# A change to a kernel

A Trainium2 kernel in raw Bass. Each change is traced through the code before it is run; then its result is given, and at the end why.

## The inputs

From the reference program:

~~~python
kernel_name = 'mk_flamingo_gated_d1_seqx_r8_868bf6'
~~~

The reference program's inputs, by name, type and shape:

~~~text
x: float32 [4, 256, 256]
ctx_512: float32 [4, 256, 64]
g_xattn: float32 [1]
g_ffn: float32 [1]
L0_xattn_W_k: float32 [64, 64]
L0_xattn_b_k: float32 [64]
L0_xattn_ln_gamma: float32 [256]
L0_xattn_ln_beta: float32 [256]
L0_ffn_router_w: float32 [256, 8]
L0_ffn_w1: float32 [8, 256, 1024]
L0_ffn_w2: float32 [8, 512, 256]
L0_ffn_w_gate: float32 [256, 1024]
L0_ffn_w_up: float32 [256, 1024]
L0_ffn_w_down: float32 [1024, 256]
~~~

## The kernel

This version passes the check below. Parts that the changes do not touch are left out, as marked.

~~~python
import concourse.bass as bass
from concourse import mybir
from contextlib import ExitStack
def gated_attention_moe(nc, x, xT, ctxT, wkT, bk, gamma, beta, g_att, g_ffn, rw, w1, w2, wg, wu, wd, out):
    f32 = mybir.dt.float32
    i32 = mybir.dt.int32
    u32 = mybir.dt.uint32
    f16 = mybir.dt.float16
    bf16 = mybir.dt.bfloat16
    ALU = mybir.AluOpType
    ACT = mybir.ActivationFunctionType
    AX = mybir.AxisListType
    P = 128
    T, D = x.shape
    NT = T // P
    HT = NT // 2
    KC = D // P
    C = ctxT.shape[0]
    NBATCH = 4
    TB = T // NBATCH
    E = rw.shape[1]
    TOPK = 2
    F2 = w1.shape[2]
    F = F2 // 2
    FC = F // P
    SI = wg.shape[1]
    SC = SI // P
    NB = (TOPK * T + E * (P - 1)) // P
    SCALE = float(D) ** -0.5
    LN_EPS, SIM_EPS = 1e-5, 1e-6
    MAGIC = float(0x5F3759DF)
    H_SCALE = 2.0 ** 11
    LOW = 2.0 ** 11
    EXP = float(2 ** 23)
    x_t = x.rearrange("(t p) d -> p t d", p=P)
    out_t = out[0:T, :].rearrange("(t p) d -> p t d", p=P)
    h_dram = nc.dram_tensor("h_rows", (T + P, D), f32).ap()
    h_t = h_dram[0:T, :].rearrange("(t p) d -> p t d", p=P)
    ctx = ExitStack()
    with ctx:
        def sb(name, shape, dt=f32):
            return ctx.enter_context(nc.sbuf_tensor(name, shape, dt))
        def sem(name):
            return ctx.enter_context(nc.semaphore(name))
        bank = [ctx.enter_context(nc.psum_tensor(f"bank{i}", [P, 512], f32)) for i in range(8)]
# ... lines 46 to 59 left out
        wd_sb = sb("wd_sb", [P, SC, D])
        N1, N2 = KC * F2, FC * D
        stage = sb("stage", [P, 2, N1 + N2])
        w1h = sb("w1h", [P, E, KC, F2], f16)
        w1l = sb("w1l", [P, E, KC, F2], f16)
        w2h = sb("w2h", [P, E, FC, D], f16)
        w2l = sb("w2l", [P, E, FC, D], f16)
        NS = KC * SI
# ... lines 68 to 71 left out
        before = sb("before", [P, P], bf16)
# ... lines 73 to 141 left out
        sumsq = sb("sumsq", [P, 2, E])
# ... lines 143 to 157 left out
        xTl = [half[:, (2 * i + 1) * D:(2 * i + 2) * D] for i in range(3)]
        flat = stage[:, :, :].rearrange("p a n -> p (a n)")
        ysb = [flat[:, i * D:(i + 1) * D] for i in range(3)]
        yhi = [flat[:, (3 + i) * D:(4 + i) * D] for i in range(3)]
# ... lines 162 to 165 left out
        raw1_in = [sem(f"raw1_in{i}") for i in range(2)]
        raw2_in = [sem(f"raw2_in{i}") for i in range(2)]
        consts, pool_step, ones_row, warm_ready = sem("consts"), sem("pool_step"), sem("ones_row"), sem("warm_ready")
        dve_step = sem("dve_step")
        ctxc_ready, kvT_done, kvc_done, kvT_ready, kvc_ready = (sem(n) for n in ("ctxc_ready", "kvT_done", "kvc_done", "kvT_ready", "kvc_ready"))
        oT_done, oT_ready, sim_done, rs_ready, zc_ready, zn_ready = (sem(n) for n in ("oT_done", "oT_ready", "sim_done", "rs_ready", "zc_ready", "zn_ready"))
        x1_ready = sem("x1_ready")
        tanh_ready, max_ready, exp_ready, rh_ready, h_ready, h_out = (sem(n) for n in ("tanh_ready", "max_ready", "exp_ready", "rh_ready", "h_ready", "h_out"))
        hT_done, hT_ready, logit_done, dlt_ready, edlt_ready = (sem(n) for n in ("hT_done", "hT_ready", "logit_done", "dlt_ready", "edlt_ready"))
        picks_ready, pre_done, load_ready, tab_done, rows_ready, factors_ready = (sem(n) for n in ("picks_ready", "pre_done", "load_ready", "tab_done", "rows_ready", "factors_ready"))
        sup_done, ssilu_ready, sact_ready, sdown_done, sum_ready, sum_out = (sem(n) for n in ("sup_done", "ssilu_ready", "sact_ready", "sdown_done", "sum_ready", "sum_out"))
        sq1_ready, norm1_done, scale1_ready, high1_ready, low1_ready = (sem(n) for n in ("sq1_ready", "norm1_done", "scale1_ready", "high1_ready", "low1_ready"))
        sq2_ready, norm2_done, scale2_ready, high2_ready, low2_ready = (sem(n) for n in ("sq2_ready", "norm2_done", "scale2_ready", "high2_ready", "low2_ready"))
        scaled2_ready = sem("scaled2_ready")
        sqs_ready, norms_done, scales_ready, scaleds_ready, highs_ready, lows_ready = (
            sem(n) for n in ("sqs_ready", "norms_done", "scales_ready", "scaleds_ready", "highs_ready", "lows_ready"))
        hTh_ready, hTl_ready = sem("hTh_ready"), sem("hTl_ready")
        xg_in = [sem(f"xg_in{i}") for i in range(3)]
        xT_done, xh_ready, xl_ready, gate_done, up_done, silu_ready, act_ready = (
            sem(n) for n in ("xgT_done", "xh_ready", "xl_ready", "gate_done", "up_done", "silu_ready", "act_ready"))
        aT_done, ah_ready, al_ready, y_done, yhi_ready, y_ready, y_added = (
            sem(n) for n in ("aT_done", "ah_ready", "al_ready", "y_done", "yhi_ready", "y_ready", "y_added"))
        SIM_BANK = (0, 1, 5, 7)
        G_BANK, U_BANK, Y_BANK = (0, 1), (2, 7), (3, 4)
        YB_BANK = (3, 4, 7)
        def sim_of(t):
            return bank[SIM_BANK[t // 2]][:, (t % 2) * D:(t % 2 + 1) * D]
        SLOTS = []
        for hf in range(2):
            SLOTS += [("up", hf, c) for c in range(SC)] + [("down", hf, t) for t in range(HT)]
        BASE = (1, 4, 7, 9, 12, 15, 18, 20)
        def prepare(k, *what):
            for lead, step in what:
                for e in range(E):
                    if BASE[e] - lead == k:
                        step(e)
        block = ctx.enter_context(nc.Block())
        @block.sync
        def _(sp):
            def raw1(e):
                sp.dma_start(stage[:, e % 2, 0:N1].rearrange("p (k f) -> p k f", k=KC),
                             w1[e].rearrange("(k p) f -> p k f", p=P)).then_inc(raw1_in[e % 2], 16)
            def raw2(e):
                sp.dma_start(stage[:, e % 2, N1:].rearrange("p (c d) -> p c d", c=FC),
                             w2[e].rearrange("(c p) d -> p c d", p=P)).then_inc(raw2_in[e % 2], 16)
            sp.dma_start(ctx_sb[0:C, :], ctxT).then_inc(ctx_in, 16)
            sp.dma_start(wk_sb[0:C, :], wkT).then_inc(wk_in, 16)
            sp.dma_start(wk_sb[C:C + 1, :], bk.rearrange("(a n) -> a n", a=1)).then_inc(wk_in, 16)
            sp.dma_start(xT_sb[:, :, :], xT.rearrange("(k p) t -> p k t", p=P)).then_inc(xT_in, 16)
            sp.dma_start(x_sb[:, :, :], x_t).then_inc(x_in, 16)
            sp.dma_start(gates[:, 0:1], g_att.partition_broadcast(P)).then_inc(gate_in, 16)
            sp.dma_start(gates[:, 1:2], g_ffn.partition_broadcast(P)).then_inc(gate_in, 16)
            sp.dma_start(gam_sb, gamma.partition_broadcast(P)).then_inc(gate_in, 16)
            sp.dma_start(bet_sb, beta.partition_broadcast(P)).then_inc(gate_in, 16)
            sp.dma_start(rw_sb[:, :, :], rw.rearrange("(k p) e -> p k e", p=P)).then_inc(gate_in, 16)
            sp.dma_start(raws[:, 0:NS].rearrange("p (k f) -> p k f", k=KC), wg.rearrange("(k p) f -> p k f", p=P)).then_inc(wg_in, 16)
            sp.dma_start(raws[:, NS:].rearrange("p (k f) -> p k f", k=KC), wu.rearrange("(k p) f -> p k f", p=P)).then_inc(wu_in, 16)
            raw1(0)
            raw2(0)
            raw1(1)
            raw2(1)
# ... lines 227 to 245 left out
        def _(pool):
# ... lines 247 to 267 left out
            def wide(scale, n):
                return scale.to_broadcast([P, n])
# ... lines 270 to 277 left out
            def gather(b):
                pool.indirect_dma_start(out=xg[b % 3], out_offset=None, in_=h_dram,
                                        in_offset=bass.IndirectOffsetOnAxis(ap=rows[:, b:b + 1], axis=0)
                                        ).then_inc(xg_in[b % 3], 16)
            for e in range(E):
                pool.wait_ge(scale2_ready, e + 1)
                pool.tensor_tensor(stage[:, e % 2, N1:], stage[:, e % 2, N1:], wide(wscale[:, 1, e:e + 1], N2), ALU.mult).then_inc(scaled2_ready, 1)
                pool.wait_ge(high2_ready, e + 1)
                pool.tensor_tensor(w2l[:, e, :, :].rearrange("p c d -> p (c d)"), stage[:, e % 2, N1:],
                                   w2h[:, e, :, :].rearrange("p c d -> p (c d)"), ALU.subtract).then_inc(low2_ready, 1)
                if e == E - 3:
                    pool.wait_ge(h_out, 48)
# ... lines 290 to 303 left out
        def _(dve):
            steps_done = [0]
            def link(ins, between=()):
                steps_done[0] += 1
                ins.then_inc(dve_step, 1)
                if between:
                    between.pop(0)()
                dve.wait_ge(dve_step, steps_done[0])
            def mark(ins):
                steps_done[0] += 1
                ins.then_inc(dve_step, 1)
            def rsqrt(to, v, a, b, between=()):
                y, p, q = r_y[:, a:b], r_p[:, a:b], r_q[:, a:b]
                link(dve.tensor_scalar(y.bitcast(i32), v.bitcast(i32), 1, None, ALU.logical_shift_right), between)
                link(dve.tensor_scalar(y.bitcast(i32), y.bitcast(i32), -1.0, MAGIC, ALU.mult, ALU.add), between)
                for n in range(3):
                    link(dve.tensor_tensor(p, y, y, ALU.mult), between)
                    link(dve.scalar_tensor_tensor(q, p, -0.5, v, ALU.mult, ALU.mult), between)
                    link(dve.scalar_tensor_tensor(to if n == 2 else y, q, 1.5, y, ALU.add, ALU.mult), between)
            def scale_of(e, m, norm_done, scale_ready):
                dve.wait_ge(norm_done, e + 1)
                link(dve.tensor_scalar(nexp_i[:, m, e:e + 1], bank[6][:, m * E + e:m * E + e + 1].bitcast(i32), 24, None, ALU.logical_shift_right))
                dve.tensor_copy(nexp[:, m, e:e + 1], nexp_i[:, m, e:e + 1])
                dve.tensor_scalar(wscale[:, m, e:e + 1].bitcast(i32), nexp_i[:, m, e:e + 1], -EXP, 204.0 * EXP,
                                  ALU.mult, ALU.add).then_inc(scale_ready, 1)
            def scale1_of(e):
                scale_of(e, 0, norm1_done, scale1_ready)
            def scale2_of(e):
                scale_of(e, 1, norm2_done, scale2_ready)
            def low1_of(e):
                dve.wait_ge(high1_ready, e + 1)
                dve.scalar_tensor_tensor(w1l[:, e, :, :].rearrange("p k f -> p (k f)"), stage[:, e % 2, 0:N1], wscale[:, 0, e:e + 1],
                                         w1h[:, e, :, :].rearrange("p k f -> p (k f)"), ALU.mult, ALU.subtract).then_inc(low1_ready, 1)
            def shared_exponent(m):
                def run():
                    dve.wait_ge(norms_done, m + 1)
                    mark(dve.tensor_scalar(nexp_s[:, m:m + 1], bank[6][:, 2 * E + m:2 * E + m + 1].bitcast(i32), 24, None, ALU.logical_shift_right))
                return run
            def shared_scale(m):
                def run():
                    dve.tensor_scalar(wscale_s[:, m:m + 1].bitcast(i32), nexp_s[:, m:m + 1], -EXP, 204.0 * EXP, ALU.mult, ALU.add).then_inc(scales_ready, 1)
                    dve.tensor_scalar(up_f[:, m:m + 1].bitcast(i32), nexp_s[:, m:m + 1], 39.0, EXP, ALU.add, ALU.mult)
                return run
            dve.memset(warm[:, :], 0.0).then_inc(warm_ready, 1)
            dve.wait_ge(ctx_in, 16)
            link(dve.tensor_reduce(cmean[:, :], ctx_sb[0:C, :].rearrange("c (b j) -> c b j", b=NBATCH), AX.X, ALU.add))
            link(dve.tensor_scalar(cmean[:, :], cmean[:, :], -1.0 / TB, None, ALU.mult))
            for b in range(NBATCH):
                last = dve.tensor_scalar(ctxc_sb[:, b * TB:(b + 1) * TB], ctx_sb[0:C, b * TB:(b + 1) * TB],
                                         cmean[:, b:b + 1], None, ALU.add)
            last.then_inc(ctxc_ready, 1)
            dve.wait_ge(x_in, 16)
            for t in range(NT):
                last = dve.bn_stats(stats[:, t, :], x_sb[:, t, :])
            link(last)
            for t in range(NT):
                last = dve.bn_aggr(mvx[:, t, :], stats[:, t, :])
            link(last)
            link(dve.tensor_scalar(var[:, :], mvx[:, :, 1], LN_EPS, None, ALU.add))
            rsqrt(rx[:, :], var[:, :], 0, NT)
            link(dve.tensor_scalar(rx[:, :], rx[:, :], SCALE, None, ALU.mult))
            def sim_stats(t):
                def run():
                    if t % 2 == 0:
                        dve.wait_ge(sim_done, t // 2 + 1)
                    mark(dve.bn_stats(stats[:, t, :], sim_of(t)))
                return run
            def centred(t):
                return lambda: dve.scalar_tensor_tensor(z_sb[:, t, :], sim_of(t), mvs[:, t, 0:1], gam_sb,
                                                        ALU.subtract, ALU.mult).then_inc(zc_ready, 1)
            def sim_factor(a, b, between):
                for t in range(a, b):
                    last = dve.bn_aggr(mvs[:, t, :], stats[:, t, :])
                link(last)
                link(dve.tensor_tensor(var[:, a:b], rx[:, a:b], rx[:, a:b], ALU.mult), between)
                link(dve.tensor_tensor(var[:, a:b], var[:, a:b], mvs[:, a:b, 1], ALU.mult), between)
                link(dve.tensor_scalar(var[:, a:b], var[:, a:b], SIM_EPS, None, ALU.add), between)
                rsqrt(rs[:, a:b], var[:, a:b], a, b, between)
                dve.scalar_tensor_tensor(rs[:, a:b], rs[:, a:b], -1.0, rx[:, a:b], ALU.mult, ALU.mult).then_inc(rs_ready, 1)
            def largest(t):
                def run():
                    dve.wait_ge(zn_ready, t + 1)
                    dve.tensor_tensor_reduce(out=z_sb[:, t, :], in0=z_sb[:, t, :], in1=bet_sb, scale=1.0, scalar=3.0e38,
                                             op0=ALU.add, op1=ALU.min, accum_out=nmax[:, t:t + 1]).then_inc(max_ready, 1)
                return run
            def weights(a, b, between=()):
                dve.wait_ge(exp_ready, b)
                link(dve.reciprocal(einv[:, a:b], esum[:, a:b]), between)
                link(dve.tensor_scalar(einv[:, a:b], einv[:, a:b], tanhs[:, 0:1], None, ALU.mult), between)
            def attended(t):
                return lambda: dve.scalar_tensor_tensor(x_sb[:, t, :], z_sb[:, t, :], einv[:, t:t + 1], x_sb[:, t, :],
                                                        ALU.mult, ALU.add).then_inc(x1_ready, 1)
            def stats_of(t):
                def run():
                    dve.wait_ge(x1_ready, t + 1)
                    mark(dve.bn_stats(stats[:, t, :], x_sb[:, t, :]))
                return run
            def norm_factor(a, b, between):
                for t in range(a, b):
                    last = dve.bn_aggr(mvh[:, t, :], stats[:, t, :])
                link(last)
                link(dve.tensor_scalar(var[:, a:b], mvh[:, a:b, 1], LN_EPS, None, ALU.add), between)
                rsqrt(rh[:, a:b], var[:, a:b], a, b, between)
                dve.scalar_tensor_tensor(offh[:, a:b], rh[:, a:b], -1.0, mvh[:, a:b, 0], ALU.mult, ALU.mult).then_inc(rh_ready, 1)
            def settle():
                dve.wait_ge(dve_step, steps_done[0])
            dve.wait_ge(gate_in, 80)
            link(dve.tensor_scalar(bet_sb, bet_sb, -1.0, None, ALU.mult))
            for t in range(HT):
                sim_stats(t)()
            shared_exponent(0)()
            settle()
            shared_scale(0)()
            between = [centred(t) for t in range(HT)] + [sim_stats(t) for t in range(HT, NT)] + [shared_exponent(1), shared_scale(1)]
            sim_factor(0, HT, between)
            assert not between
            settle()
            between = [centred(t) for t in range(HT, NT)] + [largest(t) for t in range(HT)]
            sim_factor(HT, NT, between)
            assert not between
            weights(0, HT)
            for t in range(HT):
                attended(t)()
            for t in range(HT):
                stats_of(t)()
            settle()
            between = [largest(t) for t in range(HT, NT)]
            norm_factor(0, HT, between)
            assert not between
            scale1_of(0)
            weights(HT, NT)
            for t in range(HT, NT):
                attended(t)()
            def hT_low(hf):
                for k in range(KC):
                    dve.wait_ge(hTh_ready, hf * KC + k + 1)
                    dve.scalar_tensor_tensor(hTl[:, k, hf * 512:(hf + 1) * 512], bank[(5, 4)[k]][:, :], H_SCALE,
                                             hTh[:, k, hf * 512:(hf + 1) * 512], ALU.mult, ALU.subtract).then_inc(hTl_ready, 1)
            for t in range(HT, NT):
                stats_of(t)()
            settle()
            hT_low(0)
            norm_factor(HT, NT, [])
            def top_two():
                dve.wait_ge(logit_done, 2)
                link(dve.tensor_copy(logit[:, :, :].rearrange("p t e -> p (t e)"), bank[3][:, 0:NT * E]))
                for t in range(NT):
                    last = dve.max(top[:, t, :], logit[:, t, :])
                link(last)
                dve.tensor_tensor(dlt[:, :], top[:, :, 1], top[:, :, 0], ALU.subtract).then_inc(dlt_ready, 1)
            def pick():
                for t in range(NT):
                    last = dve.max_index(topi[:, t, :], top[:, t, :], logit[:, t, :])
                link(last)
                link(dve.tensor_copy(idxf[:, :, :], topi[:, :, 0:TOPK].rearrange("p t k -> p k t")))
                link(dve.tensor_tensor(hot_e[:, :, :, :].rearrange("p k t e -> p (k t) e"),
                                       iota_e[:, :].unsqueeze(1).to_broadcast([P, TOPK * NT, E]),
                                       idxf[:, :, :].rearrange("p k t -> p (k t)").unsqueeze(2).to_broadcast([P, TOPK * NT, E]),
                                       ALU.is_equal))
                dve.memset(picks[:, NT, :], 0.0)
                dve.tensor_tensor(picks[:, 0:NT, :], hot_e[:, 0, :, :], hot_e[:, 1, :, :], ALU.add).then_inc(picks_ready, 1)
            def scores():
                dve.wait_ge(edlt_ready, 1)
                link(dve.tensor_scalar(score[:, 0, :], edlt[:, :], 1.0, None, ALU.add))
                link(dve.reciprocal(score[:, 0, :], score[:, 0, :]))
                link(dve.tensor_scalar(score[:, 0, :], score[:, 0, :], tanhs[:, 1:2], None, ALU.mult))
                link(dve.tensor_tensor(score[:, 1, :], score[:, 0, :], edlt[:, :], ALU.mult))
            def starts():
                dve.wait_ge(pre_done, 1)
                link(dve.tensor_copy(pre[:, :, :].rearrange("p t e -> p (t e)"), bank[5][:, 0:(NT + 1) * E]))
                link(dve.tensor_tensor(over[:, :, :], pre[:, NT, :].unsqueeze(2).to_broadcast([P, E, NT]), steps[:, :, :], ALU.is_gt))
                link(dve.tensor_reduce(nblk[:, :], over[:, :, :], AX.X, ALU.add))
                link(dve.tensor_tensor(cum[:, :, :], upto[:, :, :], nblk[:, :].unsqueeze(1).to_broadcast([P, E, E]), ALU.mult))
                link(dve.tensor_reduce(bend[:, :], cum[:, :, :], AX.X, ALU.add))
                link(dve.tensor_tensor(sstart[:, :], bend[:, :], nblk[:, :], ALU.subtract))
                link(dve.tensor_scalar(sstart[:, :], sstart[:, :], float(P), None, ALU.mult))
                link(dve.tensor_tensor(pre[:, 0:NT, :], pre[:, 0:NT, :], sstart[:, :].unsqueeze(1).to_broadcast([P, NT, E]), ALU.add))
            def slots():
                for k in range(TOPK):
                    last = dve.tensor_tensor(slotp[:, k, :, :], hot_e[:, k, :, :], pre[:, 0:NT, :], ALU.mult)
                link(last)
                link(dve.tensor_reduce(slotf[:, :], slotp[:, :, :, :].rearrange("p k t e -> p (k t) e"), AX.X, ALU.add))
                link(dve.tensor_copy(sloti[:, :], slotf[:, :]))
                dve.tensor_scalar(posi[:, 0, :], sloti[:, :], P.bit_length() - 1, None, ALU.logical_shift_right)
                link(dve.tensor_scalar(posi[:, 1, :], sloti[:, :], P - 1, None, ALU.bitwise_and))
                link(dve.tensor_copy(posf[:, :, :], posi[:, :, :]))
            def loads():
                dve.wait_ge(h_out, 48)
                link(dve.tensor_tensor(hot_b[:, :, :], iota_b[:, :].unsqueeze(1).to_broadcast([P, TOPK * NT, NB]),
                                       posf[:, 0, :].unsqueeze(2).to_broadcast([P, TOPK * NT, NB]), ALU.is_equal))
                for k in range(TOPK):
                    dve.tensor_tensor(load[:, k * NT:(k + 1) * NT, 0, :], hot_b[:, k * NT:(k + 1) * NT, :],
                                      back_of[:, :].unsqueeze(2).to_broadcast([P, NT, NB]), ALU.mult)
                dve.tensor_tensor(load[:, :, 1, :], hot_b[:, :, :],
                                  score[:, :, :].rearrange("p k t -> p (k t)").unsqueeze(2).to_broadcast([P, TOPK * NT, NB]), ALU.mult)
            def places():
                dve.tensor_tensor(hot_j, iota_j[:, :].unsqueeze(1).to_broadcast([P, TOPK * NT, P]),
                                  posf[:, 1, :].unsqueeze(2).to_broadcast([P, TOPK * NT, P]), ALU.is_equal).then_inc(load_ready, 1)
            def block_experts():
                link(dve.tensor_tensor(bge[:, :, :], iota_b[:, :].unsqueeze(2).to_broadcast([P, NB, E]),
                                       bend[:, :].unsqueeze(1).to_broadcast([P, NB, E]), ALU.is_ge))
                link(dve.tensor_reduce(bexp[:, :], bge[:, :, :], AX.X, ALU.add))
                link(dve.tensor_scalar(bexp[:, :], bexp[:, :], float(E - 1), None, ALU.min))
                link(dve.tensor_copy(bexpi[:, :], bexp[:, :]))
                link(dve.tensor_tensor(bge[:, :, :], iota_e[:, :].unsqueeze(1).to_broadcast([P, NB, E]),
                                       bexp[:, :].unsqueeze(2).to_broadcast([P, NB, E]), ALU.is_equal))
            def slot_rows():
                dve.wait_ge(tab_done, 1)
                link(dve.tensor_copy(tab[:, :, :].rearrange("p a b -> p (a b)"), bank[5][:, 0:2 * NB]))
                link(dve.tensor_scalar(padrow[:, :], tab[:, 0, :], 0.0, row_of[:, 0:1], ALU.is_equal, ALU.mult))
                link(dve.tensor_tensor(padrow[:, :], padrow[:, :], tab[:, 0, :], ALU.subtract))
                dve.tensor_scalar(rows[:, :], padrow[:, :], float(T), None, ALU.add).then_inc(rows_ready, 1)
            def factors():
                for m in range(2):
                    link(dve.tensor_tensor(bnm[:, :, :], bge[:, :, :], nexp[:, m, :].unsqueeze(1).to_broadcast([P, NB, E]), ALU.mult))
                    link(dve.tensor_reduce(bnx[:, m, :], bnm[:, :, :], AX.X, ALU.add))
                dve.tensor_scalar(silu_f[:, :].bitcast(i32), bnx[:, 0, :], 39.0, EXP, ALU.add, ALU.mult)
                dve.tensor_scalar(act_f[:, :].bitcast(i32), bnx[:, 0, :], -EXP, 181.0 * EXP, ALU.mult, ALU.add)
                link(dve.scalar_tensor_tensor(y_x[:, :], bnx[:, 0, :], 2.0, bnx[:, 1, :], ALU.mult, ALU.add))
                link(dve.tensor_scalar(y_x[:, :], y_x[:, :], -81.0, 0.0, ALU.add, ALU.max))
                link(dve.tensor_scalar(y_f[:, :].bitcast(i32), y_x[:, :], 254.0, EXP, ALU.min, ALU.mult))
                link(dve.tensor_tensor(y_f[:, :], y_f[:, :], tab[:, 1, :], ALU.mult))
                dve.tensor_scalar(y_fl[:, :], y_f[:, :], 1.0 / LOW, None, ALU.mult).then_inc(factors_ready, 1)
            def x_low(i, s):
                dve.wait_ge(xh_ready, i + 1)
                dve.scalar_tensor_tensor(xTl[s], bank[5][:, 0:D], H_SCALE, xTh[s], ALU.mult, ALU.subtract).then_inc(xl_ready, 1)
            routing = {3: [top_two], 4: [pick], 6: [starts, slots], 7: [scores, loads], 8: [places], 9: [block_experts], 11: [slot_rows], 22: [factors]}
            n_up = n_down = 0
            for s, (kind, hf, c) in enumerate(SLOTS):
                if kind == "up":
                    dve.wait_ge(ssilu_ready, n_up + 1)
                    dve.scalar_tensor_tensor(saT[:, c, :], bank[U_BANK[n_up % 2]][:, :], up_f[:, 1:2], sgs[n_up % 2],
                                             ALU.mult, ALU.mult).then_inc(sact_ready, 1)
                    n_up += 1
                else:
                    dve.wait_ge(sdown_done, n_down + 1)
                    dve.scalar_tensor_tensor(x_sb[:, n_down, :], bank[Y_BANK[n_down % 2]][:, 0:D], tanhs[:, 1:2], x_sb[:, n_down, :],
                                             ALU.mult, ALU.add).then_inc(sum_ready, 1)
                    n_down += 1
                prepare(s, (2, scale1_of), (1, scale2_of), (0, low1_of))
                if s == 1:
                    hT_low(1)
                for stage_ in routing.get(s, []):
                    stage_()
                if s == 21:
                    x_low(0, 0)
                if s == 22:
                    x_low(1, 1)
            def mult(i):
                dve.wait_ge(silu_ready, i + 1)
                dve.wait_ge(up_done, i + 1)
                dve.scalar_tensor_tensor(act[:, :], bank[2][:, :], act_f[:, bass.ds(i, 1)], sg, ALU.mult, ALU.mult).then_inc(act_ready, 1)
            def a_low(i):
                dve.wait_ge(ah_ready, i + 1)
                dve.scalar_tensor_tensor(aTl, aTh, -LOW, bank[6][:, :], ALU.mult, ALU.add).then_inc(al_ready, 1)
            def y_sum(i, s, added):
                dve.wait_ge(yhi_ready, i + 1)
                if added is not None:
                    dve.wait_ge(y_added, added)
                dve.scalar_tensor_tensor(ysb[s], bank[YB_BANK[s]][:, D:2 * D], y_fl[:, bass.ds(i, 1)], yhi[s],
                                         ALU.mult, ALU.add).then_inc(y_ready, 1)
            mult(0)
            for i in range(1, 4):
                a_low(i - 1)
                x_low(i + 1, (i + 1) % 3)
                mult(i)
                y_sum(i - 1, (i - 1) % 3, None)
            with dve.Fori(1, (NB - 2) // 3) as j:
                for u in range(3):
                    i = j * 3 + (u + 1)
                    a_low(i - 1)
                    x_low(i + 1, (u + 2) % 3)
                    mult(i)
                    y_sum(i - 1, u, (i - 3) * 16)
            i = NB - 1
            a_low(i - 1)
            mult(i)
            y_sum(i - 1, (i - 1) % 3, 16 * (i - 3))
            a_low(i)
            y_sum(i, i % 3, 16 * (i - 2))
        @block.scalar
        def _(se):
            def sq1_of(e):
                se.wait_ge(raw1_in[e % 2], 16 * (e // 2 + 1))
                se.activation(w1h[:, e, :, :].rearrange("p k f -> p (k f)"), stage[:, e % 2, 0:N1], ACT.Square,
                              accum_out=sumsq[:, 0, e:e + 1]).then_inc(sq1_ready, 1)
            def sq2_of(e):
                se.wait_ge(raw2_in[e % 2], 16 * (e // 2 + 1))
                se.activation(w2h[:, e, :, :].rearrange("p c d -> p (c d)"), stage[:, e % 2, N1:], ACT.Square,
                              accum_out=sumsq[:, 1, e:e + 1]).then_inc(sq2_ready, 1)
            def high1_of(e):
                se.wait_ge(scale1_ready, e + 1)
                se.activation(w1h[:, e, :, :].rearrange("p k f -> p (k f)"), stage[:, e % 2, 0:N1], ACT.Copy,
                              scale=wscale[:, 0, e:e + 1]).then_inc(high1_ready, 1)
            def high2_of(e):
                se.wait_ge(scaled2_ready, e + 1)
                se.activation(w2h[:, e, :, :].rearrange("p c d -> p (c d)"), stage[:, e % 2, N1:], ACT.Copy).then_inc(high2_ready, 1)
            def shared_square(m):
                se.wait_ge((wg_in, wu_in)[m], 16)
                se.activation(wsh[:, m, :, :].rearrange("p k f -> p (k f)"), raws[:, m * NS:(m + 1) * NS], ACT.Square,
                              accum_out=sumsq_s[:, m:m + 1]).then_inc(sqs_ready, 1)
            def shared_high(m):
                se.wait_ge(scaleds_ready, m + 1)
                se.activation(wsh[:, m, :, :].rearrange("p k f -> p (k f)"), raws[:, m * NS:(m + 1) * NS], ACT.Copy).then_inc(highs_ready, 1)
            se.wait_ge(kvc_done, 1)
            se.activation(kvc_sb[:, :, :].rearrange("p t c -> p (t c)"), bank[2][:, :], ACT.Copy).then_inc(kvc_ready, 1)
            for n in range(2):
                se.wait_ge(kvT_done, n + 1)
                se.activation(kvT_sb[:, n * 512:(n + 1) * 512], bank[n][0:C, :], ACT.Copy).then_inc(kvT_ready, 1)
            for n in range(2):
                se.wait_ge(oT_done, n + 1)
                se.activation(oT_sb[:, n * 512:(n + 1) * 512], bank[3 + n][0:C, :], ACT.Copy).then_inc(oT_ready, 1)
            se.wait_ge(gate_in, 80)
            se.activation(tanhs[:, :], gates[:, :], ACT.Tanh).then_inc(tanh_ready, 1)
            shared_square(0)
            shared_square(1)
            sq1_of(0)
            def scaled(a, b):
                se.wait_ge(rs_ready, a // HT + 1)
                for t in range(a, b):
                    se.wait_ge(zc_ready, t + 1)
                    se.activation(z_sb[:, t, :], z_sb[:, t, :], ACT.Copy, scale=rs[:, t:t + 1]).then_inc(zn_ready, 1)
            def exponentials(a, b):
                for t in range(a, b):
                    se.wait_ge(max_ready, t + 1)
                    se.activation(z_sb[:, t, :], z_sb[:, t, :], ACT.Exp, bias=nmax[:, t:t + 1], scale=-1.0,
                                  accum_out=esum[:, t:t + 1]).then_inc(exp_ready, 1)
            shared_high(0)
            scaled(0, HT)
            exponentials(0, HT)
            shared_high(1)
            scaled(HT, NT)
            exponentials(HT, NT)
            sq2_of(0)
            def normed(hf):
                se.wait_ge(rh_ready, hf + 1)
                for t in range(hf * HT, (hf + 1) * HT):
                    se.activation(h_sb[:, t, :], x_sb[:, t, :], ACT.Identity, bias=offh[:, t:t + 1], scale=rh[:, t:t + 1]).then_inc(h_ready, 1)
            def hT_of(hf):
                for k in range(KC):
                    se.wait_ge(hT_done, hf * KC + k + 1)
                    se.activation(hTh[:, k, hf * 512:(hf + 1) * 512], bank[(5, 4)[k]][:, :], ACT.Copy, scale=H_SCALE).then_inc(hTh_ready, 1)
                for k in range(KC):
                    se.wait_ge(hTl_ready, hf * KC + k + 1)
                    se.activation(hT32[hf][:, k, :], bank[(5, 4)[k]][:, :], ACT.Copy).then_inc(hT_ready, 1)
            def x_high(i, s):
                se.wait_ge(xT_done, i + 1)
                se.activation(xTh[s], bank[5][:, 0:D], ACT.Copy, scale=H_SCALE).then_inc(xh_ready, 1)
            normed(0)
            hT_of(0)
            n_up = 0
            for s, (kind, hf, c) in enumerate(SLOTS):
                if kind == "up":
                    se.wait_ge(sup_done, n_up + 1)
                    if n_up >= 2:
                        se.wait_ge(sact_ready, n_up - 1)
                    se.activation(sgs[n_up % 2], bank[G_BANK[n_up % 2]][:, :], ACT.Silu, scale=up_f[:, 0:1]).then_inc(ssilu_ready, 1)
                    n_up += 1
                if s == 0:
                    normed(1)
                if s == 1:
                    hT_of(1)
                if s == 4:
                    se.wait_ge(dlt_ready, 1)
                    se.activation(edlt[:, :], dlt[:, :], ACT.Exp).then_inc(edlt_ready, 1)
                prepare(s, (-1, high2_of), (1, high1_of), (3, sq1_of), (2, sq2_of))
                if s == 21:
                    x_high(0, 0)
                if s == 22:
                    x_high(1, 1)
            def silu(i):
                se.wait_ge(gate_done, i + 1)
                se.activation(sg, bank[0][:, :], ACT.Silu, scale=silu_f[:, bass.ds(i, 1)]).then_inc(silu_ready, 1)
            def a_high(i):
                se.wait_ge(aT_done, i + 1)
                se.activation(aTh, bank[6][:, :], ACT.Copy, scale=1.0 / LOW).then_inc(ah_ready, 1)
            def y_high(i, s):
                se.wait_ge(y_done, i + 1)
                se.activation(yhi[s], bank[YB_BANK[s]][:, 0:D], ACT.Copy, scale=y_f[:, bass.ds(i, 1)]).then_inc(yhi_ready, 1)
            se.wait_ge(factors_ready, 1)
            silu(0)
            se.wait_ge(low1_ready, E)
            se.wait_ge(low2_ready, E)
            with se.Fori(0, (NB - 2) // 3) as j:
                for u in range(3):
                    i = j * 3 + (u + 1)
                    a_high(i - 1)
                    x_high(i + 1, (u + 2) % 3)
                    silu(i)
                    y_high(i - 1, u)
            a_high(NB - 2)
            silu(NB - 1)
            y_high(NB - 2, (NB - 2) % 3)
            a_high(NB - 1)
            y_high(NB - 1, (NB - 1) % 3)
        @block.tensor
        def _(pe):
            def warm_up(n, b):
                for _ in range(n):
                    pe.matmul(bank[b][:, :], warm[:, 0:P], warm[:, :], start=True, stop=True)
            pe.wait_ge(warm_ready, 1)
            warm_up(12, 7)
            pe.wait_ge(wk_in, 32)
            pe.wait_ge(ctxc_ready, 1)
# ... lines 708 to 731 left out
            for m in range(2):
# ... lines 733 to 735 left out
                pe.matmul(bank[6][:, 2 * E + m:2 * E + m + 1], ones[:, :], sumsq_s[:, m:m + 1], start=True, stop=True).then_inc(norms_done, 1)
            def norm1(e):
                pe.wait_ge(sq1_ready, e + 1)
                pe.wait_ge(scales_ready, 2)
                if e:
                    pe.wait_ge(scale2_ready, e)
                pe.matmul(bank[6][:, e:e + 1], ones[:, :], sumsq[:, 0, e:e + 1], start=True, stop=True).then_inc(norm1_done, 1)
            def norm2(e):
                pe.wait_ge(sq2_ready, e + 1)
                pe.wait_ge(scale1_ready, e + 1)
                pe.matmul(bank[6][:, E + e:E + e + 1], ones[:, :], sumsq[:, 1, e:e + 1], start=True, stop=True).then_inc(norm2_done, 1)
            def router(hf):
                pe.wait_ge(hT_ready, KC * (hf + 1))
                for t in range(HT):
                    tt = hf * HT + t
                    for k in range(KC):
                        last = pe.matmul(bank[3][:, tt * E:(tt + 1) * E], hT32[hf][:, k, t * P:(t + 1) * P], rw_sb[:, k, :],
                                         start=(k == 0), stop=(k == KC - 1))
                last.then_inc(logit_done, 1)
            def trans_h(hf):
                for t in range(HT):
                    if t == 0 and hf:
                        pe.wait_ge(hT_ready, KC)
                    pe.wait_ge(h_ready, hf * HT + t + 1)
                    for k in range(KC):
                        last = pe.transpose(bank[(5, 4)[k]][:, t * P:(t + 1) * P], h_sb[:, hf * HT + t, k * P:(k + 1) * P], ident[:, :])
                        if t == HT - 1:
                            last.then_inc(hT_done, 1)
            def prefix():
                pe.wait_ge(picks_ready, 1)
                NP = (NT + 1) * E
                pe.matmul(bank[5][:, 0:NP], before[:, :], picks[:, :, :].rearrange("p t e -> p (t e)"), start=True, stop=False)
                for t in range(NT):
                    last = pe.matmul(bank[5][:, (t + 1) * E:NP].rearrange("p (t e) -> p t e", e=E), ones_b[:, :],
                                     picks[:, t:t + 1, :].to_broadcast([P, NT - t, E]), start=False, stop=(t == NT - 1))
                last.then_inc(pre_done, 1)
            def table():
                pe.wait_ge(load_ready, 1)
                for n in range(TOPK * NT):
                    last = pe.matmul(bank[5][:, 0:2 * NB], hot_j[:, n, :], load[:, n, :, :].rearrange("p a b -> p (a b)"),
                                     start=(n == 0), stop=(n == TOPK * NT - 1))
                last.then_inc(tab_done, 1)
            def trans_x(i, s, count):
                pe.wait_ge(xg_in[s], count)
                if i is not None:
                    pe.wait_ge(xl_ready, i)
                for k in range(KC):
                    last = pe.transpose(bank[5][:, k * P:(k + 1) * P], xg[s][:, k * P:(k + 1) * P], ident[:, :])
                last.then_inc(xT_done, 1)
            norm1(0)
            pe.wait_ge(exp_ready, HT)
            warm_up(16, 2)
            trans_h(0)
            n_up = n_down = 0
            for s, (kind, hf, c) in enumerate(SLOTS):
                if kind == "up":
                    if n_up >= 2:
                        pe.wait_ge(sact_ready, n_up - 1)
                    if n_up == 0:
                        pe.wait_ge(lows_ready, 2)
                    if n_up in (0, SC):
                        pe.wait_ge(hTl_ready, KC * (hf + 1))
                    cols = slice(hf * 512, (hf + 1) * 512)
                    for m, b in ((0, bank[G_BANK[n_up % 2]]), (1, bank[U_BANK[n_up % 2]])):
                        for k in range(KC):
                            wh_, wl_ = (w_[:, m, k, c * P:(c + 1) * P] for w_ in (wsh, wsl))
                            pe.matmul(b[:, :], wh_, hTh[:, k, cols], start=(k == 0), stop=False)
                            pe.matmul(b[:, :], wh_, hTl[:, k, cols], start=False, stop=False)
                            last = pe.matmul(b[:, :], wl_, hTh[:, k, cols], start=False, stop=(k == KC - 1))
                    last.then_inc(sup_done, 1)
                    n_up += 1
                else:
                    if c == 0:
                        pe.wait_ge(sact_ready, SC * (hf + 1))
                        pe.wait_ge(down_in, 16)
                    if n_down >= 2:
                        pe.wait_ge(sum_ready, n_down - 1)
                    for m in range(SC):
                        last = pe.matmul(bank[Y_BANK[n_down % 2]][:, 0:D], saT[:, m, c * P:(c + 1) * P], wd_sb[:, m, :],
                                         start=(m == 0), stop=(m == SC - 1))
                    last.then_inc(sdown_done, 1)
                    n_down += 1
                if s == 0:
                    router(0)
                if s == 1:
                    trans_h(1)
                if s == 2:
                    router(1)
                if s == 5:
                    prefix()
                if s == 9:
                    table()
                prepare(s, (2, norm1), (1, norm2))
                if s == 20:
                    pe.wait_ge(rows_ready, 1)
                    trans_x(None, 0, 16)
                if s == 21:
                    trans_x(1, 1, 16)
            pe.wait_ge(low1_ready, E)
            pe.wait_ge(sact_ready, 2 * SC)
            def up(i, s, e):
                pe.wait_ge(xl_ready, i + 1)
                for side, b, done in ((0, bank[0], gate_done), (1, bank[2], up_done)):
                    for k in range(KC):
                        for x_, w_ in ((xTh, w1h), (xTh, w1l), (xTl, w1h)):
                            last = pe.matmul(b[:, :], x_[s][:, k * P:(k + 1) * P],
                                             w_[:, bass.ds(e, 1), k, side * F:(side + 1) * F].rearrange("p a f -> p (a f)"),
                                             start=(k == 0 and x_ is xTh and w_ is w1h), stop=(k == KC - 1 and x_ is xTl))
                    last.then_inc(done, 1)
            def trans_a(i):
                pe.wait_ge(act_ready, i + 1)
                for c in range(FC):
                    last = pe.transpose(bank[6][:, c * P:(c + 1) * P], act[:, c * P:(c + 1) * P], ident[:, :])
                last.then_inc(aT_done, 1)
            def down(i, s, e, free):
                pe.wait_ge(al_ready, i + 1)
                if free is not None:
                    pe.wait_ge(y_ready, free)
                y = bank[YB_BANK[s]]
                for c in range(FC):
                    for w_ in (w2h, w2l):
                        pe.matmul(y[:, 0:D], aTh[:, c * P:(c + 1) * P], w_[:, bass.ds(e, 1), c, :].rearrange("p a d -> p (a d)"),
                                  start=(c == 0 and w_ is w2h), stop=(c == FC - 1 and w_ is w2l))
                for c in range(FC):
                    last = pe.matmul(y[:, D:2 * D], aTl[:, c * P:(c + 1) * P], w2h[:, bass.ds(e, 1), c, :].rearrange("p a d -> p (a d)"),
                                     start=(c == 0), stop=(c == FC - 1))
                last.then_inc(y_done, 1)
            def expert_of(i):
                return pe.value_load(bexpi[0:1, bass.ds(i, 1)], min_val=0, max_val=E - 1)
            up(0, 0, expert_of(0))
            pe.wait_ge(low2_ready, E)
            pe.wait_ge(sum_ready, NT)
            for i in range(1, 4):
                trans_a(i - 1)
                trans_x(i + 1, (i + 1) % 3, 16 * ((i + 1) // 3 + 1))
                up(i, i % 3, expert_of(i))
                down(i - 1, (i - 1) % 3, expert_of(i - 1), None)
            with pe.Fori(1, (NB - 2) // 3) as j:
                for u in range(3):
                    i = j * 3 + (u + 1)
                    e_up, e_down = expert_of(i), expert_of(i - 1)
                    trans_a(i - 1)
                    trans_x(i + 1, (u + 2) % 3, (j + (1 if u == 0 else 2)) * 16)
                    up(i, (u + 1) % 3, e_up)
                    down(i - 1, u, e_down, i - 3)
            i = NB - 1
            trans_a(i - 1)
            up(i, i % 3, expert_of(i))
            down(i - 1, (i - 1) % 3, expert_of(i - 1), i - 3)
            trans_a(i)
            down(i, i % 3, expert_of(i), i - 2)
_PAD = 128
def kernel(x, ctx_512, g_xattn, g_ffn, L0_xattn_W_k, L0_xattn_b_k, L0_xattn_ln_gamma, L0_xattn_ln_beta,
           L0_ffn_router_w, L0_ffn_w1, L0_ffn_w2, L0_ffn_w_gate, L0_ffn_w_up, L0_ffn_w_down):
    import numpy as np
    import concourse.bacc as bacc
    from concourse import mybir as mb
    from concourse.bass_utils import run_bass_kernel_spmd
    nc = bacc.Bacc("TRN2", target_bir_lowering=False, num_devices=1)
    B, S, D = x.shape
    x2 = np.ascontiguousarray(np.asarray(x).reshape(B * S, D))
    c2 = np.asarray(ctx_512).reshape(B * S, -1)
    ins = {
        "x": x2, "xT": x2.T, "ctxT": c2.T, "wkT": np.asarray(L0_xattn_W_k).T, "bk": L0_xattn_b_k,
        "gamma": L0_xattn_ln_gamma, "beta": L0_xattn_ln_beta, "g_att": g_xattn, "g_ffn": g_ffn,
        "rw": L0_ffn_router_w, "w1": L0_ffn_w1, "w2": L0_ffn_w2, "wg": L0_ffn_w_gate, "wu": L0_ffn_w_up, "wd": L0_ffn_w_down,
    }
    arrays, args = {}, []
    for name, a in ins.items():
        a = np.ascontiguousarray(a)
        arrays[f"in_{name}"] = a
        args.append(nc.dram_tensor(f"in_{name}", a.shape, mb.dt.from_np(a.dtype), kind="ExternalInput").ap())
    args.append(nc.dram_tensor("out_rows", (B * S + _PAD, D), mb.dt.float32, kind="ExternalOutput").ap())
# ... lines 909 to 912 left out
~~~

## The check

Each version is built for the chip and then run in the instruction-level simulator with its race detector on. The run must end, and the outputs must be finite and agree with the reference within bounds. A version can fail by a data race, a semaphore race, a deadlock, NaN or inf, wrong values, a read of memory that it has not written, or a refusal by the build. The simulator fills memory that was never written with NaN and refuses most reads of bytes that still belong to an earlier tile.

## Change 1, to the kernel above

~~~diff
--- before.py
+++ after.py
@@ -193,7 +193,7 @@
         SLOTS = []
         for hf in range(2):
             SLOTS += [("up", hf, c) for c in range(SC)] + [("down", hf, t) for t in range(HT)]
-        BASE = (1, 4, 7, 9, 12, 15, 18, 20)
+        BASE = (2, 5, 8, 10, 12, 15, 18, 21)
         def prepare(k, *what):
             for lead, step in what:
                 for e in range(E):
@@ -334,6 +334,9 @@
                 dve.wait_ge(high1_ready, e + 1)
                 dve.scalar_tensor_tensor(w1l[:, e, :, :].rearrange("p k f -> p (k f)"), stage[:, e % 2, 0:N1], wscale[:, 0, e:e + 1],
                                          w1h[:, e, :, :].rearrange("p k f -> p (k f)"), ALU.mult, ALU.subtract).then_inc(low1_ready, 1)
+            def high2_of(e):
+                dve.wait_ge(scaled2_ready, e + 1)
+                dve.tensor_copy(w2h[:, e, :, :].rearrange("p c d -> p (c d)"), stage[:, e % 2, N1:]).then_inc(high2_ready, 1)
             def shared_exponent(m):
                 def run():
                     dve.wait_ge(norms_done, m + 1)
@@ -430,7 +433,6 @@
             between = [largest(t) for t in range(HT, NT)]
             norm_factor(0, HT, between)
             assert not between
-            scale1_of(0)
             weights(HT, NT)
             for t in range(HT, NT):
                 attended(t)()
@@ -527,7 +529,7 @@
             def x_low(i, s):
                 dve.wait_ge(xh_ready, i + 1)
                 dve.scalar_tensor_tensor(xTl[s], bank[5][:, 0:D], H_SCALE, xTh[s], ALU.mult, ALU.subtract).then_inc(xl_ready, 1)
-            routing = {3: [top_two], 4: [pick], 6: [starts, slots], 7: [scores, loads], 8: [places], 9: [block_experts], 11: [slot_rows], 22: [factors]}
+            routing = {4: [top_two], 5: [pick], 7: [starts], 8: [slots, scores], 9: [loads, places], 10: [block_experts], 12: [slot_rows], 22: [factors]}
             n_up = n_down = 0
             for s, (kind, hf, c) in enumerate(SLOTS):
                 if kind == "up":
@@ -540,9 +542,9 @@
                     dve.scalar_tensor_tensor(x_sb[:, n_down, :], bank[Y_BANK[n_down % 2]][:, 0:D], tanhs[:, 1:2], x_sb[:, n_down, :],
                                              ALU.mult, ALU.add).then_inc(sum_ready, 1)
                     n_down += 1
-                prepare(s, (2, scale1_of), (1, scale2_of), (0, low1_of))
                 if s == 1:
                     hT_low(1)
+                prepare(s, (2, scale1_of), (1, scale2_of), (-1, high2_of), (0, low1_of))
                 for stage_ in routing.get(s, []):
                     stage_()
                 if s == 21:
@@ -595,9 +597,6 @@
                 se.wait_ge(scale1_ready, e + 1)
                 se.activation(w1h[:, e, :, :].rearrange("p k f -> p (k f)"), stage[:, e % 2, 0:N1], ACT.Copy,
                               scale=wscale[:, 0, e:e + 1]).then_inc(high1_ready, 1)
-            def high2_of(e):
-                se.wait_ge(scaled2_ready, e + 1)
-                se.activation(w2h[:, e, :, :].rearrange("p c d -> p (c d)"), stage[:, e % 2, N1:], ACT.Copy).then_inc(high2_ready, 1)
             def shared_square(m):
                 se.wait_ge((wg_in, wu_in)[m], 16)
                 se.activation(wsh[:, m, :, :].rearrange("p k f -> p (k f)"), raws[:, m * NS:(m + 1) * NS], ACT.Square,
@@ -634,7 +633,6 @@
             shared_high(1)
             scaled(HT, NT)
             exponentials(HT, NT)
-            sq2_of(0)
             def normed(hf):
                 se.wait_ge(rh_ready, hf + 1)
                 for t in range(hf * HT, (hf + 1) * HT):
@@ -663,10 +661,10 @@
                     normed(1)
                 if s == 1:
                     hT_of(1)
-                if s == 4:
+                if s == 5:
                     se.wait_ge(dlt_ready, 1)
                     se.activation(edlt[:, :], dlt[:, :], ACT.Exp).then_inc(edlt_ready, 1)
-                prepare(s, (-1, high2_of), (1, high1_of), (3, sq1_of), (2, sq2_of))
+                prepare(s, (1, high1_of), (3, sq1_of), (2, sq2_of))
                 if s == 21:
                     x_high(0, 0)
                 if s == 22:
@@ -782,10 +780,10 @@
                 for k in range(KC):
                     last = pe.transpose(bank[5][:, k * P:(k + 1) * P], xg[s][:, k * P:(k + 1) * P], ident[:, :])
                 last.then_inc(xT_done, 1)
-            norm1(0)
             pe.wait_ge(exp_ready, HT)
-            warm_up(16, 2)
+            warm_up(22, 2)
             trans_h(0)
+            warm_up(10, 2)
             n_up = n_down = 0
             for s, (kind, hf, c) in enumerate(SLOTS):
                 if kind == "up":
@@ -819,11 +817,11 @@
                     router(0)
                 if s == 1:
                     trans_h(1)
-                if s == 2:
+                if s == 3:
                     router(1)
-                if s == 5:
+                if s == 6:
                     prefix()
-                if s == 9:
+                if s == 10:
                     table()
                 prepare(s, (2, norm1), (1, norm2))
                 if s == 20:
@@ -873,7 +871,8 @@
             with pe.Fori(1, (NB - 2) // 3) as j:
                 for u in range(3):
                     i = j * 3 + (u + 1)
-                    e_up, e_down = expert_of(i), expert_of(i - 1)
+                    e_down = e_up if u else expert_of(i - 1)
+                    e_up = expert_of(i)
                     trans_a(i - 1)
                     trans_x(i + 1, (u + 2) % 3, (j + (1 if u == 0 else 2)) * 16)
                     up(i, (u + 1) % 3, e_up)
~~~

### Trace

1. Hunks in order.
- `BASE` changes from (1,4,7,9,12,15,18,20) to (2,5,8,10,12,15,18,21). This shifts the `prepare` steps of experts 0, 1, 2, 3 and 7 by one slot.
- `high2_of` is added on DVE. It reads `stage[:, e % 2, N1:]`, writes `w2h[e]` and increments `high2_ready`.
- The early DVE `scale1_of(0)` is removed.
- `routing` moves: top_two 4, pick 5, starts 7, slots and scores 8, loads and places 9, block_experts 10, slot_rows 12.
- DVE `hT_low(1)` moves ahead of `prepare`, and `prepare` gains `(-1, high2_of)`.
- ACT loses `high2_of` and the early `sq2_of(0)`. The `edlt` exponential moves to slot 5.
- PE loses the early `norm1(0)`. Warm-ups on bank 2 become 22 and 10. router(1) moves to 3, prefix to 6, table to 10.
- In the PE loop, `e_down` reuses the previous `e_up`.

2. Slot count. The 512-column halves give HT=4 and NT=8. Routing at 22 and BASE[7]+1=22 need at least 23 slots. `SLOTS` has 2·(SC+4) entries, and the old code already ran `factors` at slot 22, so SC≥8. With SC=8 there are 24 slots: up 0–7, down 8–11, up 12–19, down 20–23. The highest new index, `high2_of(7)`, is 22, so no step is dropped at the top.

3. Is any step lost or doubled at the bottom?
- For e=0, lead 3 gives slot -1. `sq1_of(0)` therefore comes only from the explicit call, which stays.
- Lead 2 gives slot 0 for sq2(0), norm1(0) and scale1(0), whose explicit calls are removed.
- Lead 1 gives slot 1 for norm2(0), scale2(0) and high1(0). low1(0) is at 2 and high2(0) at 3.

Each runs exactly once.

4. Do slots 0 and 1 make a cycle?
- Slot 0: PE runs up, router(0), then norm1(0), which waits `sq1_ready` 1 and `scales_ready` 2. Both come from before the slot loop.
- DVE scale1(0) waits `norm1_done` 1 after finishing sact(0). ACT runs silu, normed(1) (rh_ready 2, pre-loop) and sq2(0).
- Slot 1: PE trans_h(1) needs `h_ready` from ACT slot 0 and `hT_ready` 2 from hT_of(0).
- ACT hT_of(1) waits `hT_done` and then `hTl_ready`. DVE `hT_low(1)` waits `hTh_ready`, which ACT gives before it waits on `hTl_ready`.
- PE norm2(0) then waits `sq2_ready` 1 and `scale1_ready` 1, both from slot 0. DVE scale2(0) comes after hT_low(1), and ACT high1(0) needs only scale1(0).

No cycle.

5. Can weight preparation deadlock over the two stage buffers? The reload waits in SP are left out. Taking the data dependence alone:
- sq1(2) on ACT slot 5 needs low1(0), DVE slot 2. sq2(2) at 6 needs low2(0), after high2(0) at 3.
- sq1(3) at 7 needs low1(1) at 5. sq2(3) at 8 needs high2(1) at 6.
- sq1(4) at 9 needs low1(2) at 8. sq2(4) at 10 needs high2(2) at 9.
- sq1(5) at 12 needs low1(3) at 10. sq2(5) at 13 needs high2(3) at 11.
- sq1(7) at 18 needs low1(5) at 15. sq2(7) at 19 needs high2(5) at 16.

Each source precedes its user, also if SP alternates raw1 and raw2 in order. DVE slot 11 runs scale2(4) and then high2(3). scale2(4) needs sq2(4), which depends on high2(2) at 9 and not on high2(3), so it closes.

6. Pool and DVE. Pool(e) waits `scale2_ready`, multiplies, raises `scaled2_ready`, waits `high2_ready`, then subtracts. DVE high2(e) at BASE+1 follows scale2(e) at BASE-1, and Pool's previous wait is met by high2(e-1) in an earlier slot. At e=5 Pool waits `h_out` 48, which comes from stores of h. `loads` on DVE now waits the same at slot 9 instead of 7, so it asks no more of SP than before.

7. Is the new writer of `w2h` ordered? sq2 on ACT writes squares there, then sq2_ready → PE norm2 → DVE scale2 → Pool → scaled2_ready → DVE. The write after the write is ordered. Pool waits `high2_ready` before it reads, and PE waits `low2_ready` E before down. `high2_ready` now has DVE as its only incrementer. The operands are SBUF fp32 to SBUF fp16, legal for a DVE copy.

8. Which ordering did ACT lose by giving up `scaled2_ready`? ACT writes `yhi` into stage only after `se.wait_ge(low2_ready, E)`. DVE writes `ysb` after `yhi_ready`. Both remain covered.

9. Does `factors` at 22 read `nexp[:, 1, 7]` safely? The copy is now at slot 20 and carries no increment. The following tensor_scalar increments `scale2_ready`. At slot 22 `high2_of(7)` waits `scaled2_ready` 8, which Pool raises only after `scale2_ready` 8. DVE is strict FIFO, so the wait covers the copy. `prepare` stands ahead of routing in the slot, and this closes it.

10. Bank 6. norm2(e) waits `scale1_ready` e+1 and norm1(e) waits `scale2_ready` e. For the close pair e=3,4: norm1(4) at PE slot 10 needs scale2(3), DVE slot 9; norm2(4) at 11 needs scale1(4), slot 10. norm1(7) at 19 needs scale2(6) at 17. Reads and writes stay apart.

11. Banks 2, 4, 5 after removing norm1(0). Warm-up on bank 2 still follows `exp_ready` HT. The additional ten matmuls precede up(0) on the same PE queue, and nobody reads bank 2 between. trans_h(0) writes bank 5, which held sims 4 and 5. It waits `h_ready`, hence `rh_ready` 1, which DVE raises after `centred(4..7)`. `warm` is indexed as its own tensor; its declaration is left out.

12. Routing chain. router(1) at PE 3 → top_two at DVE 4 → dlt → ACT exp at 5; scores at 8 waits `edlt_ready`. pick 5 → prefix 6 → starts 7 → slots 8. Prefix overwrites bank 5 after `picks_ready`, which follows `logit_done` 2, hence `hT_ready` 4, so the ACT reads are over. loads and places at 9 → table at PE 10 → slot_rows at 12. Bank 3 logits are copied at DVE 4; PE down at 8 waits `sact_ready` 8, so the copy is done.

13. `load_ready` sits on the `hot_j` instruction, directly behind the `load` writes. FIFO order on DVE makes that increment cover them. `posf` and `score` are both linked before they are read.

14. End slots. PE 20: norm2(7), then trans_x(0), which waits `rows_ready` and gather 0. DVE 21: low1(7), then x_low(0), ahead of high2(7) at 22. Could gather 0 sit behind low2(7) in Pool? That would be a cycle. The gather calls are left out. The printed `if e == E - 3: pool.wait_ge(h_out, 48)` is a wait only a gather of `h_dram` needs there, so nothing printed shows the cycle.

15. PE loop. At u=0 both experts are loaded. At u=1, `e_up` from u=0 is expert(j·3+1) = expert(i-1), and u=2 is alike. At the next trip u=0 reloads, so no value crosses the back edge. Two values are live, as before.

16. Forecast. No fault follows from the printed lines. The riskiest new access is DVE's `w2h` copy together with the late `nexp` read; `dve.wait_ge(scaled2_ready, e + 1)` closes both. The remaining doubt is the hidden placement of the gathers and SP's reload order. A pass is expected.

Verdict before the run: it passes the check (chance of passing: 85 in 100).

### Result

The version passed the check.

## Why change 1 passed

A near version failed with a data race:

~~~text
RaceCondition: Single-core race (core 0)
READ(sumsq) without proper synchronization with prior op WRITE(sumsq) which is Activation instruction #42, but this READ is only synchronized with Activation instructions through #41.
Prior Instruction I-1129 : ACT Activation wait:S[raw2_in0]>=16 out=[dt.float16@w2h_set:[[8192, 128], [1, 1024]], dt.float32@sumsq_set+8:[[16, 128], [1, 1]]] in=[dt.float32@stage_set+2048:[[6144, 128], [1, 1024]], 0, 1, 0] func=ActivationFunctionType.Square  update:S[sq2_ready]++1
[cut]
~~~

From that version to this one:

~~~diff
--- before.py
+++ after.py
@@ -634,5 +634,4 @@
             scaled(HT, NT)
             exponentials(HT, NT)
-            sq2_of(0)
             def normed(hf):
                 se.wait_ge(rh_ready, hf + 1)
~~~

The place most easily broken is expert 0's preparation. With `BASE[0]` raised from 1 to 2, `prepare`'s test `BASE[e] - lead == k` gives 2 - 2 = 0 for e=0, so `(2, sq2_of)` now runs `sq2_of(0)` in slot 0. In the earlier kernel it gave 1 - 2 = -1, which never occurs, so the explicit `sq2_of(0)` before `normed` was the only call.

The near version kept that explicit call, so the square ran twice. The first run raised `sq2_ready` to 1, which met `pe.wait_ge(sq2_ready, e + 1)` in `norm2(0)`. The second still had to write the same `sumsq` element. The message fits: Activation #42, waiting on `raw2_in0` for 16, writes `sumsq_set+8` (m=1, e=0 with E=8), while the read is synchronized only through #41. The reader is likely `norm2(0)`'s matmul; the message does not name it.

With the explicit call removed, each expert increments `sq2_ready` once, so count e+1 means expert e's sum is written. The same holds for `norm1(0)` and `scale1_of(0)`, whose explicit calls this version also lacks. `sq1_of(0)` rightly stays explicit, since 2 - 3 = -1.

The deciding rule comes from the code and the message: a wait for count e+1 covers expert e's write if each expert up to e has raised the semaphore exactly once, in order; a duplicate increment can let the wait pass before a write that still has to come.

On a chip. No chip run of this version is shown, and a pass in the simulator leaves that open.

The trace in hindsight. The forecast was right. Step 3 decided it: "Each runs exactly once" follows from slot 0 for lead 2 and slot -1 for lead 3, and it is exactly what the near version violates. Steps 5 and 14 rested on left-out SP reloads and Pool gathers, and step 11 on the left-out declaration of `warm`. The pass settles, for the simulator, that the hidden reload order and gather placement cause no deadlock.

To carry over. When a schedule table shifts and a helper runs each step whose slot index matches, recompute which first steps enter the range, and check that every explicit prologue call is dropped exactly when the helper now makes it. A duplicate increment puts every later counting wait one ahead.
